# A change to a kernel

A Trainium2 kernel in raw Bass. Each change is traced through the code before it is run; then its result is given, and at the end why.

## The inputs

From the reference program:

~~~python
kernel_name = 'mk_recurrent_d1_jaxref_r8_f4af7a'
~~~

The reference program's inputs, by name, type and shape:

~~~text
L0_attn_x: float32 [4, 256, 512]
L0_attn_wq: float32 [512, 4096]
L0_attn_wk: float32 [512, 1024]
L0_attn_wv: float32 [512, 1024]
L0_attn_wo: float32 [4096, 512]
L0_ffn_w1: int32 [5504, 64]
L0_ffn_s1: float32 [11008]
L0_ffn_w2: int32 [5504, 64]
L0_ffn_s2: float32 [11008]
L0_ffn_w3: int32 [5504, 64]
L0_ffn_s3: float32 [11008]
~~~

## The kernel

This version passes the check below. Parts that the changes do not touch are left out, as marked.

~~~python
from contextlib import ExitStack
from functools import partial
import numpy as np
import concourse.bass as bass
from concourse import mybir
B, SEQ, D = 4, 256, 512
HD, NQ, NKV = 128, 32, 8
GH = NQ // NKV
HALF = HD // 2
F = 1376
GROUP = 64
P = 128
TOK = B * SEQ
NT = TOK // P
DT = D // P
IT = 512
FT = -(-F // P)
# ... lines 18 to 25 left out
RING = CHUNKS
VH = NKV * HD // 2
# ... lines 28 to 32 left out
def build(nc, x, wq, wk, wv, wo, w13, s13, w2, s2, const, shifts, out):
# ... lines 34 to 39 left out
    vals_v = nc.dram_tensor("vals", (TOK, NKV * HD), f32, kind="Internal").ap().rearrange("(t p) n -> p t n", p=P)
    ctx = ExitStack()
    with ctx:
        def sb(name, shape, dt, at=ctx):
            return at.enter_context(nc.sbuf_tensor(name, shape, dt))
        def sem(name):
            return ctx.enter_context(nc.semaphore(name))
        gate = sb("gate", [P, NT, D], f32)
# ... lines 48 to 51 left out
        raw = sb("raw", [P, RING, D], f32)
        wih = sb("wih", [P, 5, DT, P], f32r)
        wil = sb("wil", [P, 5, DT, P], f32r)
        xh = sb("xh", [P, DT, TOK], f32r)
        xl = sb("xl", [P, DT, TOK], f32r)
        main = ctx.enter_context(ExitStack())
        ffn = ctx.enter_context(ExitStack())
        W13h = sb("W13h", [P, 2, 2, DT, P], f32r, ffn)
        W13l = sb("W13l", [P, 2, 2, DT, P], f32r, ffn)
        pk = sb("pk", [P, 2, 2, PK], i32, ffn)
        sc = sb("sc", [P, 2, 2, PK], f32, ffn)
        nib = sb("nib", [P, 2, PK], i32, ffn)
        W13 = sb("W13", [P, 2, PK], f32, ffn)
        act_h = sb("act_h", [P, 2, IT], f32, ffn)
        pk2 = sb("pk2", [P, 2, D], i32, ffn)
        sc2 = sb("sc2", [P, 2, D], f32, ffn)
        nib2 = sb("nib2", [P, D], i32, ffn)
# ... lines 69 to 74 stand in the diff
        early = ffn.enter_context(ExitStack())
        xn = sb("xn", [P, NT, D], f32, early)
        wvh = sb("wvh", [P, 2, DT, VH], f32r, early)
        wvl = sb("wvl", [P, 2, DT, VH], f32r, early)
        stage = sb("stage", [P, 4, VH], f32, early)
        early.close()
        hh = sb("hh", [P, 4, TOK], f32r, ffn)
        hl = sb("hl", [P, 4, TOK], f32r, ffn)
        W2h = sb("W2h", [P, W2R, D], f32r, ffn)
        W2l = sb("W2l", [P, W2R, D], f32r, ffn)
        ffn.close()
# ... lines 86 to 89 left out
        q = sb("q", [P, GH, IT], f32, main)
        qh = sb("qh", [P, GH, 2, P], f32r, main)
        ql = sb("ql", [P, GH, 2, P], f32r, main)
        probs = sb("probs", [P, 2 * GH, 2 * P], f32, main)
# ... lines 94 to 96 left out
        pace = sb("pace", [P, 4 * GH], f32, main)
        nmx = sb("nmx", [P, 2 * GH, 2], f32, main)
        rsum = sb("rsum", [P, 2 * GH, 2], f32, main)
        rinv = sb("rinv", [P, 2 * GH, 2], f32, main)
        ph = sb("ph", [P, 3, GH * P], f32r, main)
        pl = sb("pl", [P, 3, GH * P], f32r, main)
        oh = sb("oh", [P, 4, GH, P], f32r, main)
        woh = sb("woh", [P, GH, D], f32r, main)
        ol = sb("ol", [P, 4, GH, P], f32r, main)
        wol = sb("wol", [P, GH, D], f32r, main)
        acc = sb("acc", [P, NT, D], f32, main)
        bank = [ctx.enter_context(nc.psum_tensor(f"bank{i}", [P, 512], f32)) for i in range(8)]
# ... lines 109 to 114 stand in the diff
        w2_in = [sem(f"w2_in{i}") for i in range(2)]
        raw_in = [sem(f"raw_in{i}") for i in range(RING)]
        stats_done, mv_done, ln_small, std_done = (
            sem("stats_done"), sem("mv_done"), sem("ln_small"), sem("std_done"))
        wvh_done, wvl_first, wvl_done, vu_ps = sem("wvh_done"), sem("wvl_first"), sem("wvl_done"), sem("vu_ps")
        v_even, v_odd = sem("v_even"), sem("v_odd")
        v_kept = [sem(f"v_kept{i}") for i in range(4)]
        v_in = [sem(f"v_in{i}") for i in range(2)]
        xn_here, xn_done, xT_ps, xh_done, xl_done = sem("xn_here"), sem("xn_done"), sem("xT_ps"), sem("xh_done"), sem("xl_done")
        nib_done, W13_done, W13h_done, W13l_first, W13l_done = (
# ... lines 125 to 131 stand in the diff
        scores_ps, merged, masked, exp_done, rinv_done, probs_done = (
            sem("scores_ps"), sem("merged"), sem("masked"), sem("exp_done"), sem("rinv_done"), sem("probs_done"))
        proj_ps, cos_done, swapped, sin_done, rope_done = (
            sem("proj_ps"), sem("cos_done"), sem("swapped"), sem("sin_done"), sem("rope_done"))
        khq_done, klq_done = sem("khq_done"), sem("klq_done")
        vh_done, vl_done, kept = sem("vh_done"), sem("vl_done"), sem("kept")
        pT_ps, ph_done, pl_done = sem("pT_ps"), sem("ph_done"), sem("pl_done")
        o_ps, oh_done, ol_done = sem("o_ps"), sem("oh_done"), sem("ol_done")
        y_ps, acc_done = sem("y_ps"), sem("acc_done")
        wh_done, wl_done = sem("wh_done"), sem("wl_done")
        rest_mul, rest_done = sem("rest_mul"), sem("rest_done")
        final, last_final = sem("final"), sem("last_final")
        def wait(eng, s, value):
            if isinstance(value, int) and value <= 0:
                return
            eng.wait_ge(s, value)
# ... lines 148 to 153 stand in the diff
            return [i in tiles for tiles in PARTS].index(True)
        def turn(t, half):
            return 2 * t + half
        def unit(n):
# ... lines 158 to 163 stand in the diff
        def w2_slot(t):
            return W2R - 1 if t == FT - 1 else t % W2R
        def y_bank(g, bp, t):
            last = isinstance(g, int) and g == NKV - 1
            return t % 2 if last and (bp == 1 or t == 3) else (t + 1) % 2
# ... lines 169 to 178 left out
        def _(sp):
            def load_x(i):
                sp.dma_start(xn[:, i, :], x_v[:, i, :]).then_inc(x_in[i], 16)
            def load_wv(half, d):
                s = DT * half + d
                sp.dma_start(raw[:, s, :], wv[d * P:(d + 1) * P, half * VH:(half + 1) * VH]).then_inc(raw_in[s], 16)
            def load13(t, m):
                wait(sp, W13_done, 2 * t + m - 3)
                s = t % 2
                for half in range(2):
                    rows = slice(half * HALF, half * HALF + HALF)
                    sp.dma_start(pk[rows, s, m, :], w13[:, t, m, :]).then_inc(w13_in[s][m], 16)
                    sp.dma_start(sc[rows, s, m, :], s13[half, t, m:m + 1, :].to_broadcast([HALF, PK])) \
                        .then_inc(w13_in[s][m], 16)
            def load2(t):
                wait(sp, W2_done, t - 1)
                sp.dma_start(pk2[:, t % 2, :], w2[t]).then_inc(w2_in[t % 2], 16)
                sp.dma_start(sc2[:, t % 2, :], s2[t]).then_inc(w2_in[t % 2], 16)
            def keep_v(n):
                i, half = unit(n)
                if i % 2:
                    sp.wait_ge(v_odd, n // 2 + n % 2)
                else:
                    sp.wait_ge(v_even, n // 2 + 1)
                sp.dma_start(vals_v[:, i, half * VH:(half + 1) * VH], stage[:, n % 4, :]).then_inc(v_kept[n % 4], 16)
# ... lines 204 to 209 left out
            for d in range(DT):
                load_wv(1, d)
            for i in range(2, NT):
# ... lines 213 to 223 left out
            sp.dma_start(cst[:, 0:C_ID], const[:, 0:C_ID]).then_inc(const_in, 16)
            def load_in(slot, g, c):
                src = wk_v[:, :, bass.ds(g * HD, HD)] if c == 0 else \
                    wq_v[:, :, bass.ds(g * (GH * HD) + (c - 1) * HD, HD)]
                sp.dma_start(raw[:, slot, :].rearrange("p (t n) -> p t n", t=DT), src).then_inc(raw_in[slot], 16)
            def load_wo(slot, g, h):
                sp.dma_start(raw[:, slot, :], wo[bass.ds(g * (GH * HD) + h * HD, HD), :]).then_inc(raw_in[slot], 16)
            def load_v(g, bp):
# ... lines 232 to 239 stand in the diff
                load2(t - 2)
                if t == 3:
                    for c in range(5):
                        load_in(c, 0, c)
                    for h in range(GH):
# ... lines 245 to 247 left out
            sp.wait_ge(W2_done, FT)
            sp.wait_ge(hl_done, 2 * FT)
            for i in range(4):
                sp.wait_ge(v_kept[i], 16 * (VU // 4))
            for bp in range(2):
                load_v(0, bp)
            def group_loads(g, last):
                if not (isinstance(g, int) and g == 0):
                    for h in range(GH):
                        wait(sp, wl_done, wo_chunk(g, h) - RING + 1)
                        load_wo(5 + h, g, h)
                if not last:
                    load_v(g + 1, 0)
                    load_v(g + 1, 1)
                    for c in range(5):
                        wait(sp, wl_done, in_chunk(g + 1, c) - RING + 1)
                        load_in(c, g + 1, c)
            group_loads(0, False)
            with sp.Fori(1, NKV - 1) as g:
                group_loads(g, False)
            group_loads(NKV - 1, True)
            for t in range(NT):
                sp.wait_ge(wl_done, ALL_W + t - RING + 1)
                sp.dma_start(raw[:, t, :], x_v[:, t, :]).then_inc(raw_in[t], 16)
            for t in range(NT - 1):
                if t < NT - 2:
                    sp.wait_ge(final, t + 1)
                else:
                    sp.wait_ge(last_final, 1)
                sp.dma_start(out_v[:, t, :], gate[:, t, :]).then_inc(out_done, 16)
            for half in range(2):
                cols = slice(half * D // 2, (half + 1) * D // 2)
                sp.wait_ge(last_final, 2 + half)
                sp.dma_start(out_v[:, NT - 1, cols], gate[:, NT - 1, cols]).then_inc(out_done, 16)
            sp.wait_ge(out_done, 16 * (NT + 1))
        @block.gpsimd
        def _(pool):
# ... lines 285 to 289 left out
            def hid_lo(t, half):
                n = turn(t, half)
                pool.wait_ge(hh_done, n + 1)
                cols = slice(half * IT, half * IT + IT)
                nc.gpsimd.tensor_tensor(hl[:, t % 4, cols], act_h[:, n % 2, :], hh[:, t % 4, cols].bitcast(f32),
                                        ALU.subtract).then_inc(hl_done, 1)
            def w2_lo(t):
# ... lines 297 to 311 stand in the diff
            def w_lo(w, slot, hi, lo):
                pool.wait_ge(wh_done, w + 1)
                nc.gpsimd.tensor_tensor(lo, raw[:, slot, :], hi.bitcast(f32), ALU.subtract).then_inc(wl_done, 1)
            def flat(ap):
                return ap.rearrange("p t n -> p (t n)")
            def lo_in(g, c):
                w_lo(in_chunk(g, c), c, flat(wih[:, c]), flat(wil[:, c]))
            def lo_wo(g, h):
# ... lines 320 to 341 stand in the diff
            for h in range(3):
                lo_wo(0, h)
            sin_part(0, 0, 2)
            lo_wo(0, 3)
            sin_part(0, 0, 3)
            sin_part(0, 0, 4)
            sin_part(0, 1, 0)
            def near(g, bp, b):
                m = spread(keep.unsqueeze(1), P, GH, P)
                for p_, s_, out_ in ((ph, ph_done, ph), (pl, pl_done, pl)):
                    pool.wait_ge(s_, cnt(4, g, bp, 2 * b + 2))
                    wait(pool, o_ps, cnt(4, g, bp, 2 * b))
                    nc.gpsimd.tensor_tensor(out_[:, 2, :].rearrange("p (h n) -> p h n", h=GH),
                                            p_[:, 1, :].bitcast(f32).rearrange("p (h n) -> p h n", h=GH), m,
                                            ALU.mult).then_inc(kept, 1)
            def rest_product(t):
                pool.wait_ge(acc_done, 8 * (NKV - 2) + t + 1)
                pool.wait_ge(gate_done, NT)
                nc.gpsimd.tensor_tensor(acc[:, t, :], acc[:, t, :], gate[:, t, :], ALU.mult).then_inc(rest_mul, 1)
            def rest_sum(t):
                pool.wait_ge(rest_mul, t + 1)
                pool.wait_ge(raw_in[t], raw_use(t, NKV))
                nc.gpsimd.tensor_tensor(acc[:, t, :], acc[:, t, :], raw[:, t, :], ALU.add) \
                    .then_inc(rest_done, 1)
            def add_rest(t):
                pool.wait_ge(acc_done, 8 * (NKV - 1) + t + 1)
                nc.gpsimd.tensor_tensor(gate[:, t, :], gate[:, t, :], acc[:, t, :], ALU.add).then_inc(final, 1)
            def step(g, bp, last):
                ng, nbp = (g, 1) if bp == 0 else (g + 1, 0)
                w = bp == 0
                if last and bp == 1:
# ... lines 373 to 375 left out
                    for t in range(1, NT - 2):
                        add_rest(t)
                    return
                near(g, bp, 0)
                sin_part(ng, nbp, 0)
# ... lines 381 to 398 stand in the diff
                    for c in range(5):
                        lo_in(g + 1, c)
                elif isinstance(g, int) and g == NKV - 2:
                    for t in range(4):
                        rest_product(t)
                        rest_sum(t)
            def group(g, last=False):
                step(g, 0, last)
                step(g, 1, last)
            def first_step():
                near(0, 0, 0)
                sin_part(0, 1, 1)
                sin_part(0, 1, 2)
                sin_part(0, 1, 3)
                near(0, 0, 1)
                sin_part(0, 1, 4)
# ... lines 415 to 418 left out
            with pool.Fori(1, NKV - 2) as g:
                group(g)
            group(NKV - 2)
            group(NKV - 1, True)
        @block.scalar
        def _(act):
            def root(part):
                act.wait_ge(ln_small, 6 * part + 1)
                cols = slice(PARTS[part][0], PARTS[part][-1] + 1)
                nc.scalar.activation(std[:, 1, cols], std[:, 0, cols], ACT.Sqrt).then_inc(std_done, 1)
            def norm(i):
                act.wait_ge(ln_small, 6 * part_of(i) + 6)
# ... lines 431 to 443 left out
            def silu(t, half):
# ... lines 445 to 447 left out
                nc.scalar.activation(act_h[:, n % 2, :], bank[2 + 2 * (n % 2)][:, :], ACT.Silu).then_inc(silu_done, 1)
            def hid_hi(t, half):
                n = turn(t, half)
                act.wait_ge(h_done, n + 1)
                wait(act, ffn_ps, NT * (t // 2 - 1))
                nc.scalar.activation(hh[:, t % 4, half * IT:half * IT + IT], act_h[:, n % 2, :],
                                     ACT.Copy).then_inc(hh_done, 1)
            def w2_hi(t):
                act.wait_ge(W2_done, t + 1)
                wait(act, ffn_ps, NT * (t // 2 - W2R // 2 + 1))
                nc.scalar.activation(W2h[:, w2_slot(t), :], W2[:, t % 2, :], ACT.Copy).then_inc(W2h_done, 1)
            def wv_hi(half, d):
                s = DT * half + d
                act.wait_ge(raw_in[s], 16)
                nc.scalar.activation(wvh[:, half, d, :], raw[:, s, :], ACT.Copy).then_inc(wvh_done, 1)
            def v_out(pair, half):
# ... lines 464 to 467 left out
                nc.scalar.activation(stage[:, n % 4, :], bank[2 + n % 4][:, :], ACT.Copy).then_inc(v_even, 1)
            def w_hi(slot, n, hi):
                act.wait_ge(raw_in[slot], raw_use(slot, n))
                nc.scalar.activation(hi, raw[:, slot, :], ACT.Copy).then_inc(wh_done, 1)
# ... lines 472 to 476 left out
            act.wait_ge(warm_set, 1)
# ... lines 478 to 513 left out
            v_out(3, 1)
            for t in range(FT):
                silu(t, 0)
                hid_hi(t, 0)
# ... lines 518 to 527 stand in the diff
                    w13_hi(t + 2, 0)
                    w13_hi(t + 2, 1)
                if 4 <= t < 9:
                    hi_in(0, t - 4)
            def hi_wo(g, h):
                wait(act, y_ps, 8 * g)
                w_hi(5 + h, g, woh[:, h, :])
# ... lines 535 to 552 left out
            def exps(g, bp, b, h):
                s = 4 * b + h
                act.wait_ge(masked, cnt(8, g, bp, s + 1))
# ... lines 556 to 566 left out
            def p_hi(g, bp, b, r):
                act.wait_ge(pT_ps, cnt(4, g, bp, 2 * b + r + 1))
                wait(act, o_ps, cnt(4, g, bp, 2 * b))
                nc.scalar.activation(ph[:, r, :], T_B[r][:, :], ACT.Copy).then_inc(ph_done, 1)
            def o_hi(g, bp, j):
                act.wait_ge(o_ps, cnt(4, g, bp, j + 1))
                wait(act, y_ps, cnt(4, g, bp, j - 3))
                nc.scalar.activation(oh[:, j].rearrange("p h n -> p (h n)"), O_B[j % 2][:, :],
                                     ACT.Copy).then_inc(oh_done, 1)
            def gates(tiles):
                for t in tiles:
                    act.wait_ge(ffn_read, place(FT // 2, t))
                    nc.scalar.activation(gate[:, t, :], gate[:, t, :], ACT.Silu).then_inc(gate_done, 1)
# ... lines 580 to 584 left out
            act.wait_ge(ffn_ps, 5 * NT)
# ... lines 586 to 631 left out
            def step(g, bp, last):
# ... lines 633 to 636 left out
                if not more:
# ... lines 638 to 645 left out
                    for r in range(2):
                        p_hi(g, bp, 1, r)
# ... lines 648 to 650 left out
                p_hi(g, bp, 0, 0)
                p_hi(g, bp, 0, 1)
# ... lines 653 to 664 left out
                kq_hi(ng, nbp, 0)
                halves(ng, nbp, 2)
                exps(g, bp, 1, 2)
                exps(g, bp, 1, 3)
# ... lines 669 to 676 stand in the diff
                o_hi(g, bp, 3)
                exps(ng, nbp, 0, 0)
                kq_hi(ng, nbp, 4)
                exps(ng, nbp, 0, 1)
                if last:
# ... lines 682 to 685 left out
                if last:
# ... lines 687 to 693 left out
            def group(g, last=False):
                step(g, 0, last)
                step(g, 1, last)
            first_step()
            step(0, 1, False)
            with act.Fori(1, NKV - 1) as g:
                group(g)
            group(NKV - 1, True)
        @block.vector
        def _(dve):
# ... lines 704 to 706 left out
            def scales(part, between=None):
                tiles = PARTS[part]
                first, last = tiles[0], tiles[-1] + 1
# ... lines 710 to 712 left out
                dve.wait_ge(mv_done, last)
                v, r0, r, t = [std[:, n, first:last] for n in (0, 1, 2, 3)]
                nc.vector.tensor_scalar(v, mv[:, first:last, 1], EPS, None, ALU.add).then_inc(ln_small, 1)
# ... lines 716 to 718 left out
                nc.vector.reciprocal(r, r0).then_inc(ln_small, 1)
                dve.wait_ge(ln_small, 6 * part + 2)
                nc.vector.tensor_tensor(t, r, r, ALU.mult).then_inc(ln_small, 1)
                dve.wait_ge(ln_small, 6 * part + 3)
                nc.vector.scalar_tensor_tensor(out=r0, in0=t, scalar=-0.5, in1=v, op0=ALU.mult,
                                               op1=ALU.mult).then_inc(ln_small, 1)
                dve.wait_ge(ln_small, 6 * part + 4)
                nc.vector.scalar_tensor_tensor(out=t, in0=r0, scalar=1.5, in1=r, op0=ALU.add,
                                               op1=ALU.mult).then_inc(ln_small, 1)
                dve.wait_ge(ln_small, 6 * part + 5)
                nc.vector.scalar_tensor_tensor(out=v, in0=mv[:, first:last, 0], scalar=-1.0, in1=t, op0=ALU.mult,
                                               op1=ALU.mult).then_inc(ln_small, 1)
            def norm_here(i):
                dve.wait_ge(ln_small, 6 * part_of(i) + 5)
                nc.vector.tensor_scalar(xn[:, i, :], xn[:, i, :], mv[:, i, 0:1], std[:, 3, i:i + 1],
                                        ALU.subtract, ALU.mult).then_inc(xn_here, 1)
            def x_lo(i):
                dve.wait_ge(xh_done, i + 1)
                cols = slice(i * P, (i + 1) * P)
                nc.vector.tensor_tensor(xl[:, :, cols], bank[X_B[i]][:, :].rearrange("p (t n) -> p t n", t=DT),
                                        xh[:, :, cols].bitcast(f32), ALU.subtract).then_inc(xl_done, 1)
# ... lines 740 to 745 left out
            def scale13(t, m):
# ... lines 747 to 749 left out
                nc.vector.tensor_tensor(W13[:, m, :], nib[:, m, :], sc[:, t % 2, m, :], ALU.mult).then_inc(W13_done, 1)
# ... lines 751 to 758 left out
            def hid(t, half):
# ... lines 760 to 762 left out
                nc.vector.tensor_tensor(act_h[:, n % 2, :], act_h[:, n % 2, :], bank[3 + 2 * (n % 2)][:, :],
                                        ALU.mult).then_inc(h_done, 1)
            def dequant2(t):
                s = t % 2
                dve.wait_ge(w2_in[s], 32 * (t // 2 + 1))
                wait(dve, W2_done, t)
                nc.vector.tensor_tensor(nib2[:, :].rearrange("p (e j) -> p e j", j=4),
                                        pk2[:, s, :].rearrange("p (e j) -> p e j", j=4),
                                        spread(shc[:, 0:4].unsqueeze(1), P, P, 4), ALU.logical_shift_left) \
                    .then_inc(nib2_done, 1)
                dve.wait_ge(nib2_done, 2 * t + 1)
                nc.vector.tensor_scalar(nib2[:, :], nib2[:, :], 28, None, ALU.arith_shift_right) \
                    .then_inc(nib2_done, 1)
                dve.wait_ge(nib2_done, 2 * t + 2)
                wait(dve, W2l_done, t - 1)
                nc.vector.tensor_tensor(W2[:, s, :], nib2[:, :], sc2[:, s, :], ALU.mult).then_inc(W2_done, 1)
            def ffn_add(u, tiles=range(NT)):
                for i in tiles:
                    dve.wait_ge(ffn_ps, place(u, i))
                    src = bank[F_B[i % 4]][:, :]
                    if u == 0:
                        nc.vector.tensor_copy(gate[:, i, :], src).then_inc(ffn_read, 1)
                    else:
                        dve.wait_ge(ffn_read, 8 * u + (i - 7))
                        nc.vector.tensor_tensor(gate[:, i, :], gate[:, i, :], src, ALU.add).then_inc(ffn_read, 1)
            def wv_lo(half, d):
                s = DT * half + d
                dve.wait_ge(wvh_done, s + 1)
                nc.vector.tensor_tensor(wvl[:, half, d, :], raw[:, s, :], wvh[:, half, d, :].bitcast(f32),
                                        ALU.subtract).then_inc(wvl_done, 1)
            def v_step(pair, half):
# ... lines 794 to 797 left out
                nc.vector.tensor_tensor(stage[:, n % 4, :], bank[2 + n % 4][:, :], stage[:, n % 4 - 1, :],
                                        ALU.subtract).then_inc(v_odd, 1)
            nc.vector.memset(warm[:, :], 1.0).then_inc(warm_set, 1)
            stats(0)
            scales(0)
            norm_here(0)
            stats(1)
            scales(1, lambda: x_lo(0))
# ... lines 806 to 813 stand in the diff
            norm_here(2)
            v_step(0, 0)
            stats(4)
# ... lines 817 to 839 left out
            v_step(3, 1)
            for t in range(FT):
                if t + 2 < FT:
                    dequant13(t + 2, 0)
# ... lines 844 to 853 stand in the diff
                    ffn_add((t - 3) // 2, range(2))
                if t + 2 < FT:
                    w13_lo(t + 2, 0)
                if second_product:
# ... lines 858 to 860 left out
                if second_product:
                    ffn_add((t - 3) // 2, range(4, NT))
            def cos_part(g, bp, c):
# ... lines 864 to 867 left out
                nc.vector.tensor_tensor(dst.rearrange("p (b n) -> p b n", b=2),
                                        PJ_B[(5 * bp + c) % 2][:, :].rearrange("p (b n) -> p b n", b=2),
                                        spread(cos.unsqueeze(1), P, 2, SEQ), ALU.mult).then_inc(cos_done, 1)
# ... lines 871 to 878 left out
            def masking(g, bp, b, h0, heads=2):
                wait(dve, pT_ps, cnt(4, g, bp, 2 * b - 2))
                for h in range(h0, h0 + heads):
# ... lines 882 to 885 left out
                    nc.vector.copy_predicated(both, far.bitcast(i32), S_B[s % 2][:, P:2 * P]).then_inc(merged, 1)
# ... lines 887 to 892 left out
                    m.then_inc(masked, 1)
# ... lines 894 to 897 left out
            def both(g, bp, b, h0):
# ... lines 899 to 904 left out
                nc.vector.tensor_tensor(v, v, spread(w, P, 4, P), ALU.mult).then_inc(probs_done, 2)
            def p_lo(g, bp, b, r):
                dve.wait_ge(ph_done, cnt(4, g, bp, 2 * b + r + 1))
                nc.vector.tensor_tensor(pl[:, r, :], T_B[r][:, :], ph[:, r, :].bitcast(f32),
                                        ALU.subtract).then_inc(pl_done, 1)
# ... lines 910 to 913 left out
            def o_lo(g, bp, j):
                dve.wait_ge(oh_done, cnt(4, g, bp, j + 1))
                nc.vector.tensor_tensor(ol[:, j].rearrange("p h n -> p (h n)"), O_B[j % 2][:, :],
                                        oh[:, j].rearrange("p h n -> p (h n)").bitcast(f32),
                                        ALU.subtract).then_inc(ol_done, 1)
            def accumulate(g, bp, t):
                dve.wait_ge(y_ps, cnt(4, g, bp, t + 1))
                wait(dve, acc_done, cnt(4, g, bp, t - 7))
                a, o = acc[:, 4 * bp + t, :], O_B[y_bank(g, bp, t)][:, :]
                if isinstance(g, int) and g == 0:
                    nc.vector.tensor_copy(a, o).then_inc(acc_done, 1)
                else:
                    nc.vector.tensor_tensor(a, a, o, ALU.add).then_inc(acc_done, 1)
            def finish(bp, t):
                n = 4 * bp + t
                dve.wait_ge(y_ps, cnt(4, NKV - 1, bp, t + 1))
                dve.wait_ge(rest_done, n + 1)
                nc.vector.tensor_tensor(gate[:, n, :], O_B[y_bank(NKV - 1, bp, t)][:, :], gate[:, n, :], ALU.mult).then_inc(acc_done, 1)
                if n == NT - 2:
                    dve.wait_ge(acc_done, 8 * (NKV - 1) + n + 1)
                    nc.vector.tensor_tensor(gate[:, n, :], gate[:, n, :], acc[:, n, :], ALU.add) \
# ... lines 935 to 945 stand in the diff
                        .then_inc(last_final, 1)
            ffn_add(FT // 2 - 1, range(4))
            dve.wait_ge(const_in, 16)
# ... lines 949 to 951 left out
            ffn_add(FT // 2 - 1, range(6, NT))
# ... lines 953 to 967 left out
            def first_step():
# ... lines 969 to 972 left out
                p_lo(0, 0, 0, 0)
# ... lines 974 to 1003 left out
            def step(g, bp, last):
                ng, nbp = (g, 1) if bp == 0 else (g + 1, 0)
                more = not (last and bp == 1)
                if not more:
# ... lines 1008 to 1014 left out
                    p_lo(g, bp, 1, 0)
                    p_lo(g, bp, 1, 1)
# ... lines 1017 to 1023 left out
                p_lo(g, bp, 0, 0)
                p_lo(g, bp, 0, 1)
# ... lines 1026 to 1036 left out
                cos_part(ng, nbp, 3)
                kq_lo(ng, nbp, 1)
                if last:
                    finish(0, 0)
# ... lines 1041 to 1048 stand in the diff
                o_lo(g, bp, 3)
                kq_lo(ng, nbp, 3)
                masking(ng, nbp, 0, 1, 1)
                kq_lo(ng, nbp, 4)
                if last:
# ... lines 1054 to 1070 left out
            def group(g, last=False):
                step(g, 0, last)
                step(g, 1, last)
            first_step()
            step(0, 1, False)
            with dve.Fori(1, NKV - 1) as g:
# ... lines 1077 to 1079 left out
        def _(pe):
            def three(out_, pairs, ahead=None):
                n = len(pairs)
                for i, (sh, sl, mh, ml) in enumerate(pairs):
                    if ahead and i in ahead:
                        ahead[i]()
                    nc.tensor.matmul(out_, sh, mh, start=(i == 0), stop=False)
                    nc.tensor.matmul(out_, sh, ml, start=False, stop=False)
                    m = nc.tensor.matmul(out_, sl, mh, start=False, stop=(i == n - 1))
                return m
            def x_turn(i):
                if i in HERE:
                    pe.wait_ge(xn_here, HERE.index(i) + 1)
                else:
                    pe.wait_ge(xn_done, THERE.index(i) + 1)
                wait(pe, xl_done, i - 3)
                for d in range(DT):
                    m = nc.tensor.transpose(bank[X_B[i]][:, d * P:(d + 1) * P], xn[:, i, d * P:(d + 1) * P], ident)
                m.then_inc(xT_ps, 1)
            def w13_mult(t, half, m, ahead=None):
# ... lines 1100 to 1108 left out
                cols = slice(half * IT, half * IT + IT)
                three(bank[2 + 2 * (n % 2) + m][:, :],
                      [(W13h[:, s, m, d, :], W13l[:, s, m, d, :], xh[:, d, cols], xl[:, d, cols])
                       for d in range(DT)], ahead).then_inc(ab_ps, 1)
            def v_unit(n, ahead=None):
                i, half = unit(n)
                if n >= 4:
                    pe.wait_ge(v_odd if n % 2 else v_even, 2 * (n // 4) + half - 1)
# ... lines 1117 to 1136 stand in the diff
                        w13_mult(t, half, m)
            def w2_mult(u, pair, tiles=range(NT)):
                pe.wait_ge(W2l_done, 2 * u + len(pair))
                pe.wait_ge(hl_done, 4 * u + 2 * len(pair))
                for i in tiles:
                    wait(pe, ffn_read, 8 * u + (i - 3))
                    cols = slice(i * P, (i + 1) * P)
# ... lines 1144 to 1151 stand in the diff
            v_unit(0, partial(turned, 1))
            v_unit(1)
            v_unit(2)
            v_unit(3, partial(turned, 2, 3))
# ... lines 1156 to 1168 left out
            def project(g, bp, c, ahead=None):
# ... lines 1170 to 1172 left out
                cols = slice(bp * IT, bp * IT + IT)
                three(PJ_B[(5 * bp + c) % 2][:, :],
                      [(wih[:, c, d, :], wil[:, c, d, :], xh[:, d, cols], xl[:, d, cols])
                       for d in range(DT)], ahead).then_inc(proj_ps, 1)
            def scores(g, bp, b, h):
                s = 4 * b + h
                if b == 0:
                    pe.wait_ge(rope_done, cnt(5, g, bp, h + 2))
                wait(pe, masked, cnt(8, g, bp, s - 1))
                c = b * SEQ
                nc.tensor.matmul(S_B[s % 2][:, 0:P], q[:, h, c:c + P], k[:, bp, c:c + P], start=True, stop=True)
                if b == 0:
                    pe.wait_ge(klq_done, cnt(5, g, bp, h + 2))
                three(S_B[s % 2][:, P:3 * P], [(qh[:, h, b, :], ql[:, h, b, :], kh[:, bp, c:c + SEQ],
                                                kl[:, bp, c:c + SEQ])]).then_inc(scores_ps, 1)
# ... lines 1188 to 1197 left out
            def attend(g, bp, b, late=False):
                pe.wait_ge(vl_done, cnt(1, g, bp, 1))
                for t in range(2):
                    j = 2 * b + t
                    if b == 0:
                        wait(pe, acc_done, cnt(4, g, bp, t - 1 if late else 0))
                    else:
                        pe.wait_ge(ol_done, cnt(4, g, bp, t + 1))
                        if late or t:
                            pe.wait_ge(acc_done, cnt(4, g, bp, t + 1 if late else 1))
                    pe.wait_ge(pl_done, cnt(4, g, bp, 2 * b + t + 1))
                    near_h, near_l, both_h, both_l = [v[:, bp, 2 * b, :] for v in (vh, vl)] + [p_[:, t, :] for p_ in (ph, pl)]
                    nc.tensor.matmul(O_B[j % 2][:, :], near_h, both_h, start=True, stop=False)
                    nc.tensor.matmul(O_B[j % 2][:, :], near_h, both_l, start=False, stop=False)
                    m = nc.tensor.matmul(O_B[j % 2][:, :], near_l, both_h, start=False, stop=(t == 0))
                    if t:
                        step_h, step_l = [v[:, bp, 2 * b + 1, :] for v in (vh, vl)]
                        pe.wait_ge(kept, cnt(4, g, bp, 2 * b + 1))
                        nc.tensor.matmul(O_B[j % 2][:, :], step_h, ph[:, 2, :], start=False, stop=False)
                        nc.tensor.matmul(O_B[j % 2][:, :], step_l, ph[:, 2, :], start=False, stop=False)
                        pe.wait_ge(kept, cnt(4, g, bp, 2 * b + 2))
                        m = nc.tensor.matmul(O_B[j % 2][:, :], step_h, pl[:, 2, :], start=False, stop=True)
                    m.then_inc(o_ps, 1)
            def out_project(g, bp, t, ahead=None):
                n = y_bank(g, bp, t)
                if n == t % 2:
                    pe.wait_ge(ol_done, cnt(4, g, bp, t + 1))
                else:
                    pe.wait_ge(ol_done, cnt(4, g, bp, min(t + 2, 4)))
                if t == 3:
                    pe.wait_ge(acc_done, cnt(4, g, bp, 3 if isinstance(g, int) and g == NKV - 1 and bp == 0 else 2))
                if t == 2:
                    pe.wait_ge(acc_done, cnt(4, g, bp, 1))
                if bp == 0 and t == 0:
# ... lines 1232 to 1237 stand in the diff
            w2_mult(FT // 2 - 1, (0, 1), range(4, NT))
            project(0, 0, 2)
            w2_mult(FT // 2, (0,), range(4))
# ... lines 1241 to 1248 stand in the diff
            scores(0, 0, 0, 3)
            w2_mult(FT // 2, (0,), (5,))
            def first_step():
                def turned():
                    p_turn(0, 0, 0, 0)
                    p_turn(0, 0, 0, 1)
                scores(0, 0, 1, 0)
                scores(0, 0, 1, 1)
                project(0, 1, 1, {3: turned})
                project(0, 1, 2)
                pe.wait_ge(ffn_read, 6 * NT)
                attend(0, 0, 0)
                scores(0, 0, 1, 2)
                scores(0, 0, 1, 3)
                project(0, 1, 3)
                out_project(0, 0, 0)
                project(0, 1, 4, {1: lambda: p_turn(0, 0, 1, 0), 2: lambda: p_turn(0, 0, 1, 1)})
                scores(0, 1, 0, 0)
                attend(0, 0, 1)
                scores(0, 1, 0, 1)
                out_project(0, 0, 1)
                scores(0, 1, 0, 2)
                scores(0, 1, 0, 3)
                out_project(0, 0, 2)
                out_project(0, 0, 3)
            def step(g, bp, last):
# ... lines 1275 to 1277 left out
                if last and bp == 1:
                    out_project(g, 0, 3)
                    attend(g, bp, 0, True)
                    p_turn(g, bp, 1, 0)
                    p_turn(g, bp, 1, 1)
                    out_project(g, bp, 0)
# ... lines 1284 to 1290 stand in the diff
                scores(g, bp, 1, 1)
                project(ng, nbp, 1)
                attend(g, bp, 0)
                project(ng, nbp, 2)
                scores(g, bp, 1, 2)
                scores(g, bp, 1, 3)
                project(ng, nbp, 3)
                out_project(g, bp, 0)
                project(ng, nbp, 4, {1: lambda: p_turn(g, bp, 1, 0), 2: lambda: p_turn(g, bp, 1, 1)})
                scores(ng, nbp, 0, 0)
                attend(g, bp, 1)
                scores(ng, nbp, 0, 1)
                out_project(g, bp, 1)
                scores(ng, nbp, 0, 2)
                scores(ng, nbp, 0, 3)
                if last:
                    def first_two():
                        scores(ng, nbp, 1, 0)
                        scores(ng, nbp, 1, 1)
                    out_project(g, bp, 2, {2: first_two})
                    scores(ng, nbp, 1, 2)
                    scores(ng, nbp, 1, 3)
                    return
                out_project(g, bp, 2)
                out_project(g, bp, 3)
            def group(g, last=False):
                step(g, 0, last)
                step(g, 1, last)
# ... lines 1319 to 1353 left out
    half = np.concatenate([np.where(np.arange(P)[:, None] < HALF, 24, 28), np.full((P, 1), 28)], axis=1)
# ... lines 1355 to 1375 left out
~~~

## The check

Each version is built for the chip and then run in the instruction-level simulator with its race detector on. The run must end, and the outputs must be finite and agree with the reference within bounds. A version can fail by a data race, a semaphore race, a deadlock, NaN or inf, wrong values, a read of memory that it has not written, or a refusal by the build. The simulator fills memory that was never written with NaN and refuses most reads of bytes that still belong to an earlier tile.

## Change 1, to the kernel above

~~~diff
--- before.py
+++ after.py
@@ -69,6 +69,7 @@
         W2 = sb("W2", [P, 2, D], f32, ffn)
         shc = sb("shc", [P, 6], i32, ffn)
         warm = sb("warm", [P, 4], f32, ffn)
+        idle = sb("idle", [P, P], f32, ffn)
         stat = sb("stat", [P, NT, 6], f32, ffn)
         mv = sb("mv", [P, NT, 2], f32, ffn)
         std = sb("std", [P, 4, NT], f32, ffn)
@@ -109,6 +110,7 @@
         S_B, PJ_B, T_B, O_B = bank[0:2], bank[2:4], bank[4:6], bank[6:8]
         X_B = (0, 1, 6, 7, 0, 1, 6, 7)
         F_B = (7, 6, 1, 0)
+        last_bank = (O_B[1], S_B[0])
         const_in, id_in, shift_in, out_done = sem("const_in"), sem("id_in"), sem("shift_in"), sem("out_done")
         x_in = [sem(f"x_in{i}") for i in range(NT)]
         w13_in = [[sem(f"w13_in{i}{m}") for m in range(2)] for i in range(2)]
@@ -125,7 +127,7 @@
             sem("nib_done"), sem("W13_done"), sem("W13h_done"), sem("W13l_first"), sem("W13l_done"))
         nib2_done, W2_done, W2h_done, W2l_done = (
             sem("nib2_done"), sem("W2_done"), sem("W2h_done"), sem("W2l_done"))
-        warm_set = sem("warm_set")
+        warm_set, idle_set = sem("warm_set"), sem("idle_set")
         ab_ps, silu_done, h_done, hh_done, hl_done = (
             sem("ab_ps"), sem("silu_done"), sem("h_done"), sem("hh_done"), sem("hl_done"))
         ffn_ps, ffn_read, gate_done = sem("ffn_ps"), sem("ffn_read"), sem("gate_done")
@@ -148,6 +150,8 @@
         def cnt(per, g, bp, c):
             return 2 * per * g + (per * bp + c)
         PARTS = ((0,), (1,), (2, 3), (4, 5, 6, 7))
+        FIRST_LOW = ((0, 0), (0, 1), (0, 2), (1, 0), (1, 1))
+        THEN_LOW = ((0, 3), (1, 2), (1, 3))
         HERE = (0, 1, 2, 4, 6)
         THERE = (3, 5, 7)
         def part_of(i):
@@ -158,6 +162,7 @@
             return 2 * (n // 4) + n % 2, n // 2 % 2
         def raw_use(slot, n):
             return 16 * (n + (2 if slot < 2 * DT else 1))
+        W2_AT = [()] + [(t - 1,) for t in range(1, FT - 2)] + [(FT - 3, FT - 2), (FT - 1,)]
         W2_ORDER = [range(NT)] * (FT // 2) + [(0, 1, 2, 3, 7, 6, 4, 5)]
         def place(u, i):
             return 8 * u + W2_ORDER[u].index(i) + 1
@@ -232,8 +237,8 @@
                 wait(sp, vl_done, cnt(1, g, bp, -1))
                 sp.dma_start(vraw[:, bp, :, :], vals_v[:, bp * (IT // P):(bp + 1) * (IT // P), bass.ds(g * HD, HD)]) \
                     .then_inc(v_in[bp], 16)
-            sp.wait_ge(wvl_first, 3)
-            sp.wait_ge(wvl_done, 5)
+            sp.wait_ge(wvl_first, 5)
+            sp.wait_ge(wvl_done, 3)
             for t in range(3, FT):
                 for m in range(2):
                     load13(t, m)
@@ -297,15 +302,19 @@
                 pool.wait_ge(W2h_done, t + 1)
                 nc.gpsimd.tensor_tensor(W2l[:, w2_slot(t), :], W2[:, t % 2, :], W2h[:, w2_slot(t), :].bitcast(f32),
                                         ALU.subtract).then_inc(W2l_done, 1)
-            def wv_lo(d):
-                pool.wait_ge(wvh_done, d + 1)
-                nc.gpsimd.tensor_tensor(wvl[:, 0, d, :], raw[:, d, :], wvh[:, 0, d, :].bitcast(f32),
+            def wv_lo(half, d):
+                s = DT * half + d
+                pool.wait_ge(wvh_done, s + 1)
+                nc.gpsimd.tensor_tensor(wvl[:, half, d, :], raw[:, s, :], wvh[:, half, d, :].bitcast(f32),
                                         ALU.subtract).then_inc(wvl_first, 1)
-            pool.wait_ge(xn_here, 1)
-            wv_lo(0)
-            pool.wait_ge(xn_here, 2)
-            wv_lo(1)
-            wv_lo(2)
+            nc.gpsimd.memset(idle[:, :], 0.0).then_inc(idle_set, 1)
+            pool.wait_ge(ln_small, 6)
+            wv_lo(0, 0)
+            wv_lo(0, 1)
+            pool.wait_ge(ln_small, 12)
+            wv_lo(0, 2)
+            wv_lo(1, 0)
+            wv_lo(1, 1)
             for t in range(2):
                 for m in range(2):
                     w13_first(t, m)
@@ -320,22 +329,25 @@
                 w_lo(wo_chunk(g, h), 5 + h, woh[:, h, :], wol[:, h, :])
             for t in range(FT):
                 hid_lo(t, 0)
-                if t > 0:
-                    w2_lo(t - 1)
-                if t == FT - 1:
-                    w2_lo(t)
+                for u in W2_AT[t]:
+                    w2_lo(u)
                 hid_lo(t, 1)
                 if 4 <= t < 9:
                     lo_in(0, t - 4)
-            def sin_part(g, bp, c):
+            def sin_product(g, bp, c):
                 s = (5 * bp + c) % 2
                 pool.wait_ge(swapped, cnt(5, g, bp, c + 1))
                 v = swap[:, s, :].rearrange("p (b n) -> p b n", b=2)
                 nc.gpsimd.tensor_tensor(v, v, spread(sin.unsqueeze(1), P, 2, SEQ), ALU.mult).then_inc(sin_done, 1)
+            def sin_sum(g, bp, c):
+                s = (5 * bp + c) % 2
                 pool.wait_ge(sin_done, cnt(5, g, bp, c + 1))
                 pool.wait_ge(cos_done, cnt(5, g, bp, c + 1))
                 dst = q[:, c - 1, :] if c else k[:, bp, :]
                 nc.gpsimd.tensor_tensor(dst, dst, swap[:, s, :], ALU.add).then_inc(rope_done, 1)
+            def sin_part(g, bp, c):
+                sin_product(g, bp, c)
+                sin_sum(g, bp, c)
             pool.wait_ge(const_in, 16)
             sin_part(0, 0, 0)
             sin_part(0, 0, 1)
@@ -381,18 +393,15 @@
                 if w:
                     for h in range(GH):
                         lo_wo(g, h)
-                if last:
-                    rest_product(4)
                 sin_part(ng, nbp, 1)
-                if last:
-                    rest_product(5)
                 sin_part(ng, nbp, 2)
-                sin_part(ng, nbp, 3)
+                sin_product(ng, nbp, 3)
                 near(g, bp, 1)
+                sin_sum(ng, nbp, 3)
                 sin_part(ng, nbp, 4)
                 if last:
-                    rest_product(6)
-                    rest_product(7)
+                    for t in range(4, NT):
+                        rest_product(t)
                     for t in range(4, NT):
                         rest_sum(t)
                 elif w:
@@ -518,10 +527,8 @@
                 if t == 1:
                     for i in range(4):
                         act.wait_ge(v_kept[i], 16 * (VU // 4))
-                if t > 0:
-                    w2_hi(t - 1)
-                if t == FT - 1:
-                    w2_hi(t)
+                for u in W2_AT[t]:
+                    w2_hi(u)
                 silu(t, 1)
                 hid_hi(t, 1)
                 if t + 2 < FT:
@@ -669,8 +676,8 @@
                 halves(ng, nbp, 3)
                 kq_hi(ng, nbp, 1)
                 p_hi(g, bp, 1, 0)
+                p_hi(g, bp, 1, 1)
                 kq_hi(ng, nbp, 2)
-                p_hi(g, bp, 1, 1)
                 halves(ng, nbp, 4)
                 kq_hi(ng, nbp, 3)
                 o_hi(g, bp, 2)
@@ -806,8 +813,8 @@
             norm_here(1)
             wv_lo(0, 3)
             x_lo(1)
-            for d in range(DT):
-                wv_lo(1, d)
+            wv_lo(1, 2)
+            wv_lo(1, 3)
             stats(2)
             stats(3)
             scales(2)
@@ -844,10 +851,8 @@
                 hid(t, 0)
                 if t + 2 < FT:
                     dequant13(t + 2, 1)
-                if t > 0:
-                    dequant2(t - 1)
-                if t == FT - 1:
-                    dequant2(t)
+                for u in W2_AT[t]:
+                    dequant2(u)
                 hid(t, 1)
                 second_product = t > 2 and t % 2
                 if second_product:
@@ -935,11 +940,11 @@
                         .then_inc(last_final, 1)
             def finish_last():
                 n = NT - 1
-                dve.wait_ge(y_ps, cnt(4, NKV - 1, 1, 4))
                 dve.wait_ge(rest_done, NT)
                 for half in range(2):
+                    dve.wait_ge(y_ps, cnt(4, NKV - 1, 1, 4 + half))
                     cols = slice(half * D // 2, (half + 1) * D // 2)
-                    nc.vector.tensor_tensor(gate[:, n, cols], O_B[1][:, cols], gate[:, n, cols], ALU.mult) \
+                    nc.vector.tensor_tensor(gate[:, n, cols], last_bank[half][:, cols], gate[:, n, cols], ALU.mult) \
                         .then_inc(acc_done, 1)
                     dve.wait_ge(acc_done, ALL_Y + half)
                     nc.vector.tensor_tensor(gate[:, n, cols], gate[:, n, cols], acc[:, n, cols], ALU.add) \
@@ -1041,8 +1046,8 @@
                 else:
                     accumulate(g, bp, 0)
                 p_lo(g, bp, 1, 0)
+                p_lo(g, bp, 1, 1)
                 kq_lo(ng, nbp, 2)
-                p_lo(g, bp, 1, 1)
                 masking(ng, nbp, 0, 0, 1)
                 cos_part(ng, nbp, 4)
                 o_lo(g, bp, 2)
@@ -1117,20 +1122,29 @@
                 out_, cols = bank[2 + n % 4][:, :], slice(i * P, (i + 1) * P)
                 pe.wait_ge(xh_done, i + 1)
                 for d in range(DT):
-                    pe.wait_ge(wvh_done, DT * half + d + 1)
+                    if n in (0, 2):
+                        pe.wait_ge(wvh_done, DT * half + d + 1)
                     nc.tensor.matmul(out_, xh[:, d, cols], wvh[:, half, d, :], start=(d == 0), stop=False)
-                if ahead:
+                if ahead and n:
                     ahead()
                 pe.wait_ge(xl_done, i + 1)
                 for d in range(DT):
                     nc.tensor.matmul(out_, xl[:, d, cols], wvh[:, half, d, :], start=False, stop=False)
-                for d in range(DT):
-                    if half == 0 and d < 3:
-                        pe.wait_ge(wvl_first, d + 1)
+                if ahead and not n:
+                    ahead()
+                for d in ((0, 1, 3, 2) if half == 0 else range(DT)):
+                    if n not in (0, 2):
+                        pass
+                    elif (half, d) in FIRST_LOW:
+                        pe.wait_ge(wvl_first, FIRST_LOW.index((half, d)) + 1)
                     else:
-                        pe.wait_ge(wvl_done, d + 2 if half else 1)
-                    m = nc.tensor.matmul(out_, xh[:, d, cols], wvl[:, half, d, :], start=False, stop=(d == DT - 1))
+                        pe.wait_ge(wvl_done, THEN_LOW.index((half, d)) + 1)
+                    m = nc.tensor.matmul(out_, xh[:, d, cols], wvl[:, half, d, :], start=False,
+                                         stop=(d == (3 if half else 2)))
                 m.then_inc(vu_ps, 1)
+            def keep_busy(n):
+                for _ in range(n):
+                    nc.tensor.matmul(bank[5][:, 0:P], idle[:, :], idle[:, :], start=True, stop=True)
             def w13_tile(t):
                 for half in range(2):
                     for m in range(2):
@@ -1144,8 +1158,11 @@
                     three(bank[F_B[i % 4]][:, :],
                           [(hh[:, (2 * u + e) % 4, cols], hl[:, (2 * u + e) % 4, cols], W2h[:, w2_slot(2 * u + e), :],
                             W2l[:, w2_slot(2 * u + e), :]) for e in pair]).then_inc(ffn_ps, 1)
+            pe.wait_ge(idle_set, 1)
+            keep_busy(13)
             pe.wait_ge(id_in, 16)
             x_turn(0)
+            keep_busy(2)
             def turned(*tiles):
                 for i in tiles:
                     x_turn(i)
@@ -1232,6 +1249,14 @@
                     pe.wait_ge(wl_done, wo_chunk(g, GH - 1) + 1)
                 three(O_B[n][:, :], [(oh[:, t, h, :], ol[:, t, h, :], woh[:, h, :], wol[:, h, :])
                                      for h in range(GH)], ahead).then_inc(y_ps, 1)
+            def last_project():
+                pe.wait_ge(ol_done, cnt(4, NKV - 1, 1, 4))
+                pe.wait_ge(acc_done, cnt(4, NKV - 1, 1, 2))
+                pe.wait_ge(masked, cnt(8, NKV - 1, 1, 7))
+                for half in range(2):
+                    cols = slice(half * D // 2, (half + 1) * D // 2)
+                    three(last_bank[half][:, cols], [(oh[:, 3, h, :], ol[:, 3, h, :], woh[:, h, cols], wol[:, h, cols])
+                                                 for h in range(GH)]).then_inc(y_ps, 1)
             pe.wait_ge(h_done, 2 * FT - 1)
             project(0, 0, 0)
             project(0, 0, 1)
@@ -1241,8 +1266,9 @@
             project(0, 0, 3)
             project(0, 0, 4)
             w2_mult(FT // 2, (0,), (7, 6, 4))
+            pe.wait_ge(ffn_read, place(FT // 2, 7))
+            scores(0, 0, 0, 0)
             pe.wait_ge(ffn_read, place(FT // 2, 6))
-            scores(0, 0, 0, 0)
             scores(0, 0, 0, 1)
             project(0, 1, 0)
             scores(0, 0, 0, 2)
@@ -1284,7 +1310,7 @@
                     out_project(g, bp, 1)
                     attend(g, bp, 1, True)
                     out_project(g, bp, 2)
-                    out_project(g, bp, 3)
+                    last_project()
                     return
                 project(ng, nbp, 0)
                 scores(g, bp, 1, 0)
~~~

### Trace

1. Hunks in order.
- New SBUF tile `idle` [128,128] f32 in `ffn`, 512 B per partition; semaphore `idle_set`.
- `last_bank = (O_B[1], S_B[0])`, banks 7 and 0.
- `FIRST_LOW` (5 tiles of `wvl`, pool) and `THEN_LOW` (3 tiles, DVE).
- `W2_AT` reschedules `dequant2`, `w2_hi`, `w2_lo`.
- SP waits become `wvl_first` 5, `wvl_done` 3.
- Pool: `wv_lo(half, d)`, memset of `idle`, `ln_small` waits in place of `xn_here`.
- `sin_part` split; `near(g, bp, 1)` moved between product and sum; `rest_product(4..7)` grouped.
- ACT `p_hi(g,bp,1,1)` and DVE `p_lo(g,bp,1,1)` moved before `kq_hi`/`kq_lo(…,2)`.
- DVE keeps `wv_lo` for (0,3), (1,2), (1,3).
- `finish_last` waits per half on `y_ps`, reads `last_bank`.
- `v_unit`: weight waits only for n in (0, 2), order (0,1,3,2), `ahead` moved for n=0.
- `keep_busy` into `bank[5][:, 0:P]`, 13 then 2 matmuls.
- `last_project` replaces the final `out_project`.
- `scores(0,0,0,0)` waits on `place(5,7)`.

2. `wvl` counts. Pool increments `wvl_first` in the order (0,0),(0,1),(0,2),(1,0),(1,1), matching `FIRST_LOW`; DVE increments `wvl_done` for (0,3),(1,2),(1,3), matching `THEN_LOW`. `unit(0)` = (0,0), `unit(1)` = (1,0), `unit(2)` = (0,1), `unit(3)` = (1,1). Unit 0 waits `wvl_first` 1, 2, `wvl_done` 1, `wvl_first` 3, and `stop` falls on d=2, the last. Unit 2 waits `wvl_first` 4, 5, `wvl_done` 2, 3. Later units follow those waits in PE's stream. SP's 5 and 3 cover all eight `raw` readers. The dropped `xn_here` waits guarded `xn`; `wv_lo` touches `raw`, `wvh`, `wvl` behind `pool.wait_ge(wvh_done, s + 1)`. `ln_small` 12 comes from `scales(1)`, whose inner `x_lo(0)` needs only `x_turn(0)`, so no cycle runs through pool.

3. `keep_busy` against `v_unit`. `idle` is written by the memset; `pe.wait_ge(idle_set, 1)` precedes the reads; both operands are f32 SBUF and the output is PSUM. Bank 5 is next written by `v_unit(3)` (`bank[2 + 3 % 4]`) with `start=(d == 0)`. Is that ordered? The Trainium skill, "PSUM — Partial Sum Buffer", states that matmuls start and complete in program order, so the zeros land first and are overwritten. No other engine reads bank 5 before unit 3.

4. `idle` shifts later tensors of `ffn` by 512 B, and `main` tensors alias that scope. `idle` is last read before `x_turn(1)`, far ahead of any `main` write. Lines 86 to 89 and 94 to 96, which help fix the `main` offsets, are left out, so the overlap map cannot be formed.

5. `W2_AT` with FT = 11: [(), (0), (1), …, (7), (8, 9), (10)]. Only tile 9 moves, from t=10 to t=9. Does `dequant2(9)` at DVE t=9, before `hid(9,1)`, wait on anything behind it? It needs `w2_in[1]` ≥ 160, loaded by `load2(9)` after `W2_done` ≥ 8, and `W2l_done` ≥ 8, from `w2_lo(7)` at pool t=8. Both are earlier. W2R and the tail `load2` calls are left out. From `w2_slot`'s special case and `w2_hi`'s wait `NT * (t // 2 - W2R // 2 + 1)`, two candidates are run. W2R=6: tile 9 takes slot 3 (tile 3, pair 1) and waits `ffn_ps` 16. W2R=4: slot 1 (tile 5, pair 2), wait 24; but tile 10 would take slot 3 beside tile 7 and wait 32. Either way tile 9 shares `t // 2` = 4 with tile 8, whose identical wait sits just before it at t=9, so no new blocking arises, and the wait covers the slot's former reader. `w2_lo(9)` follows `W2h_done` 10.

6. Pool reorder. `sin_product(ng,nbp,3)` waits on `swapped`, from ACT `halves(ng,nbp,3)`, which precedes `p_hi(g,bp,1,·)`. `near(g,bp,1)` waits `ph_done`, `pl_done` at cnt+4. Does `pl_done` depend on `sin_sum(…,3)`? Before DVE's `p_lo(g,bp,1,1)` stand `cos_part(3)`, `kq_lo(1)`, `accumulate(g,bp,0)`, `p_lo(1,0)`; none needs rope of c=3, and `kq_lo(3)` comes later. On PE `p_turn(g,bp,1,1)` sits inside `project(ng,nbp,4)`, before `scores(ng,nbp,0,0)`; `attend(g,bp,1)` needs `kept` from `near`. `swap` slot of c=3 is reused at the next c=0, whose ACT wait is left out; `rope_done` counts keep their order. `ph[:,1]` writes keep `wait(act, o_ps, …)`. `rest_product(4..7)` keeps `acc_done` 48+t+1 and `gate_done` 8.

7. `scores(0,0,0,0)` writes bank 0 (`S_B[0]`). Before it, `w2_mult(5,(0,),(7,6,4))` puts tile 7 in `F_B[3]` = bank 0, tile 6 in `F_B[2]` = bank 1. `place(5,7)` = 40+4+1 = 45 and `place(5,6)` = 46. Bank 0 is free once `ffn_read` reaches 45; score h=1 in bank 1 waits 46. This holds if DVE reads in `W2_ORDER`; that call is left out, but `ffn_add` waits `place(u, i)`, which numbers PE's order.

8. `last_project`, half 0: bank 7, columns 0:256. Step (7,1): `y_bank` = t%2, so t=1 writes bank 7, then `attend(…,1,True)` j=3 writes bank 7, read by `o_hi`, `o_lo`. `ol_done` ≥ cnt(4,7,1,4) = 64 covers those readers; `acc_done` ≥ 62 covers `finish(1,1)`. `y_ps` reaches 64 and 65, matching `4 + half`. Half 1 goes to bank 0, so DVE reading bank 7 does not collide with PE. `ALL_Y + half` on `acc_done` has the same increments: 64, 65.

9. `last_project`, half 1: bank 0, columns 256:512. Who last reads bank 0? Scores of step (7,1): s = 4b+h, bank s%2; s=6 is the last in bank 0. `masking` increments `masked` once per s, so s=6 done is cnt(8,7,1,7) = 112+15 = 127, the value waited. This matches `scores`, which reuses a bank on `masked` ≥ cnt(s-1), the score two back, so `masked` releases the bank. Score s=7 reads bank 1. Is `masked` 127 reachable? DVE masks those before `p_turn`, which precedes on PE. Are T_B or O_B involved? Banks 4, 5, 6: no. `start=(i == 0)` clears bank 0's bits, then 11 matmuls accumulate in 256 columns.

10. `v_unit(0)` with `ahead` after the `xl` matmuls: `xl_done` 1 needs `x_lo(0)` only. `x_turn(1)` waits `xn_here` 2 and writes bank 1, outside bank 2's open group. DVE then runs `wv_lo(0,3)` before `x_lo(1)`, giving `wvl_done` 1 without PE. In unit 2, `wvl_done` 2, 3 follow `x_lo(1)`, fed by the transpose already issued.

11. Forecast. No printed line yields a fault on any schedule. The riskiest new access is the write of `last_bank[1]` into bank 0, closed by `pe.wait_ge(masked, cnt(8, NKV - 1, 1, 7))`; next is the 512 B shift under aliased tensors, undecidable from the printed lines. The version is expected to pass.

Verdict before the run: it passes the check (chance of passing: 77 in 100).

### Result

The version passed the check.

## Why change 1 passed

A near version failed with a data race:

~~~text
PsumBankConflict: PSUM bank conflict (core 0): DVE READ(bank7) and the earlier PE WRITE(bank7) both use PSUM bank 7, partitions 0-31, and nothing orders them: the earlier instruction is PE instruction #3827 and engine DVE is only synchronized with PE instructions through #3815.
Prior Instruction I-6322 :  PE Matmult out=[dt.float32@bank7_set+256:[[512, 128], [1, 256]]] in=[dt.float32r@woh_set+1792:[[2048, 128], [1, 256]], dt.float32r@ol_set+1920:[[2048, 128], [1, 128]]] start_tensor_calc=False stop_tensor_calc=True tile_size=(128, 128) tile_position=(0, 0)  update:S[y_ps]++1
[cut]
~~~

From that version to this one (the hunks that bear on the fault; 2 others are left out):

~~~diff
--- before.py
+++ after.py
@@ -111,4 +111,5 @@
         X_B = (0, 1, 6, 7, 0, 1, 6, 7)
         F_B = (7, 6, 1, 0)
+        last_bank = (O_B[1], S_B[0])
         const_in, id_in, shift_in, out_done = sem("const_in"), sem("id_in"), sem("shift_in"), sem("out_done")
         x_in = [sem(f"x_in{i}") for i in range(NT)]
@@ -944,5 +945,5 @@
                     dve.wait_ge(y_ps, cnt(4, NKV - 1, 1, 4 + half))
                     cols = slice(half * D // 2, (half + 1) * D // 2)
-                    nc.vector.tensor_tensor(gate[:, n, cols], O_B[1][:, cols], gate[:, n, cols], ALU.mult) \
+                    nc.vector.tensor_tensor(gate[:, n, cols], last_bank[half][:, cols], gate[:, n, cols], ALU.mult) \
                         .then_inc(acc_done, 1)
                     dve.wait_ge(acc_done, ALL_Y + half)
@@ -1249,8 +1253,9 @@
                 pe.wait_ge(ol_done, cnt(4, NKV - 1, 1, 4))
                 pe.wait_ge(acc_done, cnt(4, NKV - 1, 1, 2))
+                pe.wait_ge(masked, cnt(8, NKV - 1, 1, 7))
                 for half in range(2):
                     cols = slice(half * D // 2, (half + 1) * D // 2)
-                    three(O_B[1][:, cols], [(oh[:, 3, h, :], ol[:, 3, h, :], woh[:, h, cols], wol[:, h, cols])
-                                            for h in range(GH)]).then_inc(y_ps, 1)
+                    three(last_bank[half][:, cols], [(oh[:, 3, h, :], ol[:, 3, h, :], woh[:, h, cols], wol[:, h, cols])
+                                                 for h in range(GH)]).then_inc(y_ps, 1)
             pe.wait_ge(h_done, 2 * FT - 1)
             project(0, 0, 0)
~~~

The change splits the last output projection in two halves, so that DVE can start on half 0 while PE still computes half 1. The rule comes from the Trainium skill, "PSUM — Partial Sum Buffer": two engines on one bank and quadrant collide even at disjoint columns. The message applies the same rule.

In the near version both halves went to `O_B[1][:, cols]`, bank 7. DVE's read of half 0 in `finish_last` waited only for `y_ps` at cnt(4,7,1,4) = 64, the end of half 0 at PE #3815. The twelve matmuls of half 1 (3 × `GH`) end at #3827, which is I-6322, writing `bank7_set+256`; nothing orders the read against them. The passing kernel was safe because `dve.wait_ge(y_ps, cnt(4, NKV - 1, 1, 4))` followed one projection of the whole bank.

Here `last_bank = (O_B[1], S_B[0])` sends half 1 to bank 0, which DVE reads only after `y_ps` 65. Bank 0 last held score s=6 of step (7,1); `pe.wait_ge(masked, cnt(8, NKV - 1, 1, 7))`, value 127, is the release that `scores` uses for a bank. A version without that wait: not run. The pass is the simulator's; the chip: not run.

The trace in hindsight. Step 8 decided it: "Half 1 goes to bank 0, so DVE reading bank 7 does not collide with PE", the very pair the near version failed on; step 9 closed bank 0 with 127. Step 2's remark that the dropped `xn_here` waits guarded `xn` has no support: no printed pool line touches `xn`, and the old `wv_lo` read only `raw` and `wvh`.

Among the steps that rested on left-out lines or a guess: 4 (alias offsets), 5 (W2R tried as 6 and 4, the tail `load2` calls), 6 (the waits inside `cos_part`, `kq_lo`, `halves`), 7 (DVE's read order), 8 (`ALL_Y`), 9 (the body of `masking`, `p_turn`). The pass settles these in the simulator, the 512 B shift included. Step 11 ranked bank 0's reuse above the bank split.

To carry over. When one PSUM result is split into column halves so that DVE reads the first while PE writes the second, check that the halves lie in different banks, and that the borrowed bank's last reader is waited for.
